# A change to a kernel

A Trainium2 kernel in Tile for eight cores. Each change is traced through the code before it is run; then its result is given, and at the end why.

## The inputs

From the reference program:

~~~python
kernel_name = 'mk_seq_preln_d1_jaxref_r8_d4477a'
~~~

The reference program's inputs, by name, type and shape, before any split over the cores:

~~~text
L0_attn_x: bfloat16 [1, 2048, 256]
L0_attn_Wq: bfloat16 [256, 2048]
L0_attn_Wk: bfloat16 [256, 512]
L0_attn_Wv: bfloat16 [256, 512]
L0_attn_Wo: bfloat16 [2048, 256]
L0_attn_gq: bfloat16 [128]
L0_attn_gk: bfloat16 [128]
L0_ffn_gate_w: bfloat16 [704, 256]
L0_ffn_up_w: bfloat16 [704, 256]
L0_ffn_down_w: bfloat16 [256, 704]
L0_ffn_gate_s: bfloat16 [704]
L0_ffn_up_s: bfloat16 [704]
L0_ffn_down_s: bfloat16 [256]
~~~

## The kernel

This version passes the check below.

~~~python
from contextlib import ExitStack
import concourse.bass as bass
import concourse.tile as tile
from concourse import mybir
BF = mybir.dt.bfloat16
F32 = mybir.dt.float32
ACT = mybir.ActivationFunctionType
OP = mybir.AluOpType
ET = mybir.EngineType
AX = mybir.AxisListType
GROUPS = [list(range(8))]
EPS_LN = 1e-5
EPS_RMS = 1e-6
NT = 16
SCALE = 128.0 ** -0.5
LO, HI = 1e-25, 1e25
SMAX = 70.0
PIECES = [list(range(8)), [8, 9, 10, 11, 12], [13, 14, 15]]
CHUNKS = list(range(8))
BIAS = 0
AHEAD = 1
POST_PR = [450, 5000, 4000]
LAT = {"SP": 100, "PE": 210, "ACT": 190, "DVE": 180, "POOL": 100, "EV": 0}
class Sched:
    def __init__(self, limits):
        self.limits, self.ops, self.direct = limits, [], False
    def add(self, engs, fn, deps=(), pr=0, acq=(), rel=(), use=()):
        if self.direct:
            fn(next(iter(engs)))
            return None
        if not isinstance(engs, dict):
            engs = {engs[0]: engs[1]}
        locks = {k for _, k in acq} | set(rel) | set(use)
        self.ops.append((engs, fn, [d for d in deps if d is not None], pr, acq, rel, locks))
        return len(self.ops) - 1
    def run(self):
        ops = self.ops
        n = len(ops)
        start, end, eng_of = [None] * n, [None] * n, [None] * n
        slots = {p: [0.0] * k for p, k in self.limits.items()}
        pending, held = {}, {}
        for i, op in enumerate(ops):
            for key in op[5]:
                pending.setdefault(key, set()).add(i)
        left = [len(op[2]) for op in ops]
        users = [[] for _ in ops]
        for i, op in enumerate(ops):
            for d in op[2]:
                users[d].append(i)
        avail = {i for i in range(n) if left[i] == 0}
        free, lock = {}, {}
        order = []
        while avail:
            cand = []
            for i in avail:
                engs, _, deps, pr, acq, _, locks = ops[i]
                t0 = 0.0
                for pool, _key in acq:
                    if not slots[pool]:
                        t0 = None
                        break
                    t0 = max(t0, min(slots[pool]))
                if t0 is None:
                    continue
                best = None
                for e, cost in engs.items():
                    t = max(t0, free.get(e, 0.0)) if e != "EV" else t0
                    for d in deps:
                        de = eng_of[d]
                        lat = (0 if e in ("PE", "POOL") else 50) if de == e else LAT[de]
                        t = max(t, end[d] + lat)
                    for key in locks:
                        if key in lock and lock[key][1] != e:
                            t = max(t, lock[key][0] + LAT[lock[key][1]])
                    score = t + cost + (BIAS if e == "ACT" and t > 8000 else 0)
                    if best is None or score < best[3]:
                        best = (t, e, cost, score)
                cand.append((best[0], pr, i, best[1], best[2]))
            assert cand, "no operation can run"
            first = min(cand)
            pick = min((c for c in cand if c[3] == first[3] and c[0] <= first[0] + 60), key=lambda c: (c[1], c[0], c[2]))
            t, _, i, e, cost = pick
            start[i], end[i], eng_of[i] = t, t + cost, e
            free[e] = end[i]
            for key in ops[i][6]:
                lock[key] = (end[i], e)
            avail.remove(i)
            order.append((t, len(order), i))
            for pool, key in ops[i][4]:
                slots[pool].remove(min(slots[pool]))
                held.setdefault(key, []).append(pool)
            for key in ops[i][5]:
                pending[key].discard(i)
                if not pending[key]:
                    done = max(end[j] for j, op in enumerate(ops) if key in op[5]) + LAT[e]
                    for pool in held.pop(key):
                        slots[pool].append(done)
            for j in users[i]:
                left[j] -= 1
                if left[j] == 0:
                    avail.add(j)
        assert len(order) == n
        for _, _, i in sorted(order):
            ops[i][1](eng_of[i])
def dve(n, psum=True, mode=1):
    return ((62 if psum else 66) + n / mode) / 0.96
def act(n, psum=True):
    return n / 1.2 + (51 if psum else 93)
def pe(n, k=1):
    return k * (n / 1.95 + 3)
def input_shard_spec():
    cores = ("core_a", "core_b", "hbm")
    return {
        "L0_attn_x": (None, cores),
        "L0_attn_Wq": (None, cores),
        "L0_attn_Wk": (None, ("core_a", "core_b")),
        "L0_attn_Wv": (None, ("core_a", "core_b")),
    }
def kernel(tc, ins, outs):
    nc = tc.nc
    x = ins["L0_attn_x"]
    out = outs[0]
    sc = Sched({"b": 6, "s": 3, "m": 5, "p": 10, "sqk": 3, "sq": 4, "qn": 2, "o0": 1, "o1": 1})
    add = sc.add
    def move(eng, dst, src):
        if eng == "ACT":
            nc.scalar.copy(dst, src)
        else:
            nc.vector.tensor_copy(dst, src)
    def flex(n, psum=True, mode=1):
        return {"DVE": dve(n, psum, mode), "ACT": act(n, psum)}
    with ExitStack() as ctx:
        const = ctx.enter_context(tc.sbuf_pool(name="const", bufs=1))
        work = ctx.enter_context(tc.sbuf_pool(name="work", bufs=3))
        pwork = ctx.enter_context(tc.sbuf_pool(name="pwork", bufs=10))
        psB = ctx.enter_context(tc.psum_pool(name="psB", bufs=6))
        psO = ctx.enter_context(tc.psum_pool(name="psO", bufs=1))
        ident = const.tile([128, 128], BF, name="ident")
        nc.gpsimd.memset(ident[:], 0.0)
        nc.gpsimd.affine_select(out=ident[:], in_=ident[:], compare_op=OP.not_equal, fill=1.0, base=0,
                                pattern=[[-1, 128]], channel_multiplier=1)
        xs = const.tile([128, 2, 256], BF, name="xs")
        xv = x[0].rearrange("(t p) c -> p t c", p=128)
        xT = const.tile([128, NT, 256], BF, name="xT")
        xst = const.tile([32, 8, 256], BF, name="xst")
        wq = const.tile([128, 2, 2, 128], BF, name="wq")
        wv = const.tile([128, 2, 128], BF, name="wv")
        wk = const.tile([128, 2, 128], BF, name="wk")
        gvec = const.tile([128, 2], BF, name="gvec")
        for t in range(2):
            nc.sync.dma_start(xs[:, t, :], xv[:, t, :])
        nc.scalar.dma_start(wk[:], ins["L0_attn_Wk"].rearrange("(c p) d -> p c d", p=128))
        nc.sync.dma_start(wq[:, :, 0:2, :], ins["L0_attn_Wq"].rearrange("(c p) (h d) -> p c h d", p=128, d=128))
        nc.scalar.dma_start(wv[:], ins["L0_attn_Wv"].rearrange("(c p) d -> p c d", p=128))
        nc.scalar.dma_start(gvec[:, 0:1], ins["L0_attn_gq"].rearrange("(p o) -> p o", o=1))
        nc.scalar.dma_start(gvec[:, 1:2], ins["L0_attn_gk"].rearrange("(p o) -> p o", o=1))
        graw = const.tile([128, 6, 256], BF, name="graw")
        uraw = const.tile([128, 6, 256], BF, name="uraw")
        draw = const.tile([128, 2, 768], BF, name="draw")
        grow = const.tile([128, 768], BF, name="grow")
        urow = const.tile([128, 768], BF, name="urow")
        drow = const.tile([128, 256], BF, name="drow")
        wo = const.tile([128, 16, 256], BF, name="wo")
        nc.vector.memset(draw[:, :, 704:768], 0.0)
        for dst, row in ((graw, grow), (uraw, urow)):
            nc.vector.memset(dst[64:128, 5, :], 0.0)
            nc.vector.memset(row[:, 704:768], 0.0)
        def load_gate(w, dst, row):
            W = ins[f"L0_ffn_{w}_w"]
            nc.sync.dma_start(dst[:, 0:5, :], W[0:640, :].rearrange("(t p) c -> p t c", p=128))
            nc.sync.dma_start(dst[0:64, 5, :], W[640:704, :])
            nc.sync.dma_start(row[:, 0:704], ins[f"L0_ffn_{w}_s"][:].unsqueeze(0).to_broadcast([128, 704]))
        def load_rest(e):
            load_gate("up", uraw, urow)
            nc.sync.dma_start(draw[:, :, 0:704], ins["L0_ffn_down_w"].rearrange("(c p) i -> p c i", p=128))
            nc.sync.dma_start(drow[:], ins["L0_ffn_down_s"][:].unsqueeze(0).to_broadcast([128, 256]))
            nc.sync.dma_start(wo[:], ins["L0_attn_Wo"].rearrange("(k p) c -> p k c", p=128))
        load_gate("gate", graw, grow)
        def load_own(dst, tiles):
            for k, t in enumerate(tiles):
                nc.sync.dma_start(dst[16 * k : 16 * k + 16, :], xst[16 * (t % 2) : 16 * (t % 2) + 16, t // 2, :])
        xown = [const.tile([16 * len(tiles), 256], BF, name=f"xown{i}") for i, tiles in enumerate(PIECES)]
        def event(t):
            return add(("EV", t), lambda e: None)
        ev_x = [event(2400), event(2600)]
        ev_w = event(4500)
        ev_g = event(5000)
        ev_f = [event(5500)]
        mhalf = const.tile([128, 16], F32, name="mhalf")
        nc.gpsimd.memset(mhalf[:], -0.5)
        tri = const.tile([128, 128], BF, name="tri")
        nc.gpsimd.memset(tri[:], 1.0)
        nc.gpsimd.affine_select(out=tri[:], in_=tri[:], compare_op=OP.is_ge, fill=0.0, base=0, pattern=[[1, 128]], channel_multiplier=-1)
        ones = const.tile([128, 1], BF, name="ones")
        nc.gpsimd.memset(ones[:], 1.0)
        g2 = const.tile([128, 1], F32, name="g2")
        kg = const.tile([128, 2], BF, name="kg")
        nc.gpsimd.memset(kg[:, 0:1], 1.0)
        qT = const.tile([128, NT, 2, 128], BF, name="qT")
        kT = const.tile([128, NT * 128], BF, name="kT")
        rall = const.tile([128, NT, 2], F32, name="rall")
        ka = const.tile([128, NT], F32, name="ka")
        ssall = const.tile([128, NT, 4], F32, name="ssall")
        vx = const.tile([128, NT, 130], BF, name="vx")
        nc.gpsimd.memset(vx[:, :, 128:129], 1.0)
        rk = [const.tile([128, 2, 3], F32, name=f"rk{u}") for u in range(8)]
        def gains(e):
            nc.vector.tensor_tensor(g2[:], gvec[:, 0:1], gvec[:, 1:2], OP.mult)
            nc.vector.scalar_tensor_tensor(kg[:, 1:2], g2[:], 128.0 / SMAX ** 2, g2[:], OP.mult, OP.mult)
        o_g = add(("DVE", 140), gains, [ev_g], pr=-4000)
        done_q, done_k, done_v = {}, {}, {}
        def exchange(src, dst, stream):
            with tc.collective(replica_groups=GROUPS, shared_outs=[dst], sems=1, stream=stream) as cc:
                inc = cc.remote_dma_broadcast_einops(dst, src, remote_sem=cc.sems[0], rearrange="R (S a) t c -> S (t a) R c")
                cc.wait_inc(cc.sems[0], inc, acquire=[dst])
        ev_t, sent = [], []
        cx = {}
        def open_x(e):
            cx["stack"] = ExitStack()
            cx["cc"] = cx["stack"].enter_context(
                tc.collective(replica_groups=GROUPS, shared_outs=[xT[:, 0:8, :], xT[:, 8:16, :], xst[:]], sems=3, stream="x"))
        add(("POOL", 100), open_x, [], -9999)
        def send_own(e):
            cc = cx["cc"]
            inc = cc.remote_dma_broadcast_einops(xst[:], xs[:], remote_sem=cc.sems[2], rearrange="R (S a) t c -> S (t a) R c")
            cc.wait_inc(cc.sems[2], inc, acquire=[xst[:]])
            cx["stack"].close()
            for xo, tiles in zip(xown, PIECES):
                load_own(xo, tiles)
        def norm_own(t):
            pr = -9000 + t
            mv = const.tile([128, 2], F32, name=f"mvx{t}")
            r1 = const.tile([128, 1], F32, name=f"rx{t}")
            xc = const.tile([128, 256], BF, name=f"xc{t}")
            xo = const.tile([128, 2, 128], BF, name=f"xo{t}")
            d = {}
            def f(e):
                st = work.tile([128, 6], F32, name="st")
                nc.vector.bn_stats(st[:], xs[:, t, :])
                nc.vector.bn_aggr(mv[:], st[:])
                nc.vector.tensor_scalar(r1[:], mv[:, 1:2], EPS_LN, None, OP.add)
            o = add(("DVE", 580), f, [ev_x[t]], pr)
            def f(e):
                nc.gpsimd.tensor_tensor(r1[:], r1[:], mhalf[:, 0:1], OP.pow)
            o = add(("POOL", 505), f, [o], pr)
            def f(e):
                nc.vector.tensor_scalar(xc[:], xs[:, t, :], mv[:, 0:1], r1[:], OP.subtract, OP.mult)
            o = add(("DVE", 256), f, [o], pr)
            def f(e):
                d["x"] = psB.tile([128, 2, 128], BF, name="b")
                for c in range(2):
                    nc.tensor.transpose(d["x"][:, c, :], xc[:, 128 * c : 128 * c + 128], ident[:])
            o = add(("PE", 215), f, [o], pr, acq=[("b", f"x{t}"), ("m", f"x{t}")])
            o = add(("DVE", 200), lambda e: nc.vector.tensor_copy(xo[:], d["x"][:]), [o], pr, rel=[f"x{t}"])
            def f(e):
                dst = xT[:, 8 * t : 8 * t + 8, :]
                cc = cx["cc"]
                inc = cc.remote_dma_broadcast_einops(dst, xo[:].rearrange("p c n -> p (c n)"), remote_sem=cc.sems[t],
                                                     repeat="R p f -> S p R f")
                cc.wait_inc(cc.sems[t], inc, acquire=[dst])
            o = add(("POOL", 100), f, [o] + sent, pr)
            sent.append(o)
            ev_t.append(add(("EV", 1500 if t else 2200), lambda e: None, [o] + ev_t))
        def prep(u):
            pr = -3000 + 100 * u if u < 2 else 100 * (u - AHEAD) - 50
            accum = u < 2
            ss = ssall[:, 2 * u : 2 * u + 2, :]
            d = {}
            def xt(i, c):
                return xT[:, 8 * i + u, 128 * c : 128 * c + 128]
            def proj_kv(e):
                d["k"] = psB.tile([128, 512], F32, name="b")
                for i in range(2):
                    for c in range(2):
                        nc.tensor.matmul(d["k"][:, 128 * i : 128 * i + 128], lhsT=wk[:, c, :], rhs=xt(i, c), start=c == 0, stop=c == 1)
                for i in range(2):
                    for c in range(2):
                        nc.tensor.matmul(d["k"][:, 256 + 128 * i : 384 + 128 * i], lhsT=xt(i, c), rhs=wv[:, c, :], start=c == 0, stop=c == 1)
            def proj_q(i):
                def f(e):
                    if i == 0:
                        d["Q"] = psB.tile([128, 4, 128], F32, name="b")
                    for c in range(2):
                        nc.tensor.matmul(d["Q"][:, 2 * i : 2 * i + 2, :], lhsT=xt(i, c), rhs=wq[:, c], start=c == 0, stop=c == 1)
                return f
            ku = kT[:, 256 * u : 256 * u + 256]
            def evict_k(e):
                move(e, ku, d["k"][:, 0:256])
            def evict_v(e):
                move(e, vx[:, 2 * u : 2 * u + 2, 0:128], d["k"][:, 256:512].rearrange("p (i q) -> p i q", i=2))
            def square_k(e):
                d["sqk"] = pwork.tile([128, 256], BF, name="sqk", bufs=3)
                (nc.vector if e == "DVE" else nc.gpsimd).tensor_tensor(d["sqk"][:], ku, ku, OP.mult)
            def sum_k(e):
                d["n"] = psB.tile([128, 2, 2], F32, name="b")
                for i in range(2):
                    nc.tensor.matmul(d["n"][:, i, :], lhsT=d["sqk"][:, 128 * i : 128 * i + 128], rhs=kg[:],
                                     start=True, stop=True, skip_group_check=True)
            def bound_k(e):
                kk = d["n"]
                a = ka[:, 2 * u : 2 * u + 2]
                nc.vector.tensor_scalar(a, kk[:, :, 0], 128.0 * EPS_RMS, None, OP.add)
                nc.vector.tensor_tensor(ss[:, :, 0], a, kk[:, :, 1], OP.max)
            def square_q(i):
                def f(e):
                    if i == 0 or accum:
                        d["sq", i] = pwork.tile([128, 4, 128], BF, name="sq", bufs=4)
                    if accum:
                        for h in range(2):
                            nc.scalar.activation(d["sq", i][:, h], d["Q"][:, 2 * i + h, :], ACT.Square, scale=SCALE, accum_out=ss[:, i, h + 1 : h + 2])
                    else:
                        nc.scalar.activation(d["sq", 0][:], d["Q"][:], ACT.Square, scale=SCALE)
                return f
            def sum_q(e):
                nc.vector.tensor_reduce(ss[:, :, 1:3], d["sq", 0][:].rearrange("p (i j) q -> p i j q", i=2), AX.X, OP.add)
            def eps_q(e):
                nc.vector.tensor_scalar(ss[:, :, 1:3], ss[:, :, 1:3], EPS_RMS, None, OP.add)
            def power(e):
                m = mhalf[:, 0:6].rearrange("p (i j) -> p i j", i=2)
                nc.gpsimd.tensor_tensor(rk[u][:, :, 0:3], ss[:, :, 0:3], m, OP.pow)
            def norm(e):
                d["qn"] = pwork.tile([128, 4, 128], BF, name="qn", bufs=2)
                nc.vector.tensor_tensor(d["qn"][:].rearrange("p (i j) q -> p i j q", i=2), d["Q"][:].rearrange("p (i j) q -> p i j q", i=2),
                                        rk[u][:, :, 1:3].unsqueeze(3).to_broadcast([128, 2, 2, 128]), OP.mult)
            def tr_q(e):
                d["q"] = psB.tile([128, 4, 128], BF, name="b")
                for j in range(4):
                    nc.tensor.transpose(d["q"][:, j, :], d["qn"][:, j, :], ident[:])
            def evict_q(e):
                dst = qT[:, 2 * u : 2 * u + 2].rearrange("p t h q -> p (t h q)")
                src = d["q"][:].rearrange("p j q -> p (j q)")
                if e == "ACT":
                    nc.scalar.activation(dst, src, ACT.Copy, scale=g2[:])
                else:
                    nc.vector.tensor_scalar(dst, src, g2[:], None, OP.mult)
            K = lambda name: f"{name}{u}"
            if u == 0:
                p0 = add(("PE", pe(256, 2)), proj_q(0), [ev_t[0], ev_w], pr, acq=[("b", K("Q")), ("m", K("Q"))])
                pk = add(("PE", pe(128, 8)), proj_kv, ev_t + [ev_w], pr, acq=[("b", K("k")), ("m", K("k"))])
            else:
                pk = add(("PE", pe(128, 8)), proj_kv, ev_t + [ev_w], pr, acq=[("b", K("k")), ("m", K("k"))])
                p0 = add(("PE", pe(256, 2)), proj_q(0), [pk], pr, acq=[("b", K("Q")), ("m", K("Q"))])
            p1 = add(("PE", pe(256, 2)), proj_q(1), [ev_t[1], p0], pr, use=[K("Q")])
            ek = add(flex(256), evict_k, [pk], pr, rel=[K("k")])
            ev = add(flex(256), evict_v, [pk], pr + 4, rel=[K("k")])
            if accum:
                r = [add(("ACT", 2 * (act(128) + 93)), square_q(i), [p1 if i or u else p0], pr, acq=[("sq", K(f"sq{i}"))], rel=[K(f"sq{i}")], use=[K("Q")])
                     for i in range(2)]
            else:
                o = add(("ACT", act(512)), square_q(0), [p1], pr, acq=[("sq", K("sq"))], use=[K("Q")])
                r = [add(("DVE", dve(512, False)), sum_q, [o], pr, rel=[K("sq")])]
            qk = add(("DVE", dve(256, False, 2)), square_k, [ek], pr + 2, acq=[("sqk", K("sqk"))])
            sk = add(("PE", 60), sum_k, [qk, o_g], pr, acq=[("b", K("n")), ("m", K("n"))], rel=[K("sqk")])
            bk = add(("DVE", 190), bound_k, [sk], pr, rel=[K("n")])
            r = add(("DVE", 70), eps_q, r, pr)
            pw = add(("POOL", 1310), power, [r, bk], pr)
            nn = add(("DVE", dve(512)), norm, [pw, p1], pr, acq=[("qn", K("qn"))], rel=[K("Q")])
            tq = add(("PE", pe(128, 4)), tr_q, [nn], pr, acq=[("b", K("t")), ("m", K("t"))], rel=[K("qn")])
            cq = add({"DVE": dve(512, mode=2) + 61, "ACT": act(512) + 93}, evict_q, [tq, o_g], pr, rel=[K("t")])
            done_q[u], done_k[u], done_v[u] = cq, [ek, pw], [ev, ev]
        osb = [const.tile([128, len(t), 256], BF, name=f"osb{i}") for i, t in enumerate(PIECES)]
        where = {t: (i, k) for i, ts in enumerate(PIECES) for k, t in enumerate(ts)}
        evicted = {}
        last = {"s": None, "o0": None, "o1": None}
        def attend(ci, c):
            pr = 100 * ci
            pts, ot = {}, {}
            def score(kt, n, st):
                def f(e):
                    st["s"] = psB.tile([128, 512], F32, name="b")
                    rq = qT[:, 2 * c + 2 - n : 2 * c + 2].rearrange("p t h q -> p (t h q)")
                    nc.tensor.matmul(st["s"][:, 0 : 256 * n], lhsT=kT[:, 128 * kt : 128 * kt + 128], rhs=rq, start=True, stop=True)
                return f
            def expo(kt, n, st):
                def f(e):
                    st["p"] = pwork.tile([128, 512], BF, name="pt")
                    nc.scalar.activation(st["p"][:, 0 : 256 * n], st["s"][:, 0 : 256 * n], ACT.Exp, scale=rk[kt // 2][:, kt % 2, 0:1])
                return f
            def mask(st):
                def f(e):
                    dg = st["p"][:, 0:256].rearrange("p (h q) -> p h q", h=2)
                    if e == "DVE":
                        nc.vector.tensor_tensor(dg, dg, tri[:].unsqueeze(1).to_broadcast([128, 2, 128]), OP.mult)
                        return
                    nc.gpsimd.affine_select(out=dg, in_=dg, compare_op=OP.is_ge, fill=0.0, base=0,
                                            pattern=[[0, 2], [1, 128]], channel_multiplier=-1)
                return f
            def pv(kt, qt, n, st, first, final):
                def f(e):
                    if first:
                        ot[qt] = psO.tile([128, 2, 256], F32, name=f"o{qt}")
                    off = 256 * qt if n == 2 else 0
                    for h in range(2):
                        nc.tensor.matmul(ot[qt][:, h, 0:129], lhsT=st["p"][:, off + 128 * h : off + 128 * h + 128], rhs=vx[:, kt, 0:129],
                                         start=first and h == 0, stop=final and h == 1, skip_group_check=True)
                return f
            def evict(qt):
                def f(e):
                    r = rall[:, 2 * c + qt, :]
                    nc.vector.reciprocal(r, ot[qt][:, :, 128])
                    i, k = where[2 * c + qt]
                    dst = osb[i][:, k, :].rearrange("p (h d) -> p h d", h=2)
                    nc.vector.tensor_tensor(dst, ot[qt][:, :, 0:128], r.unsqueeze(2).to_broadcast([128, 2, 128]), OP.mult)
                return f
            dg = 2 * c
            sorder = ([0] if c else []) + [dg, dg + 1] + list(range(1, dg))
            early = list(range(min(4, dg)))
            porder = [early + [dg] + list(range(4, dg)), early + [dg, dg + 1] + list(range(4, dg))]
            ready = {}
            for kt in sorder:
                n = 1 if kt == dg + 1 else 2
                st = {}
                pts[kt] = (n, st)
                key = f"s{c}_{kt}"
                o = add(("PE", pe(256 * n)), score(kt, n, st), [done_q[c], done_k[kt // 2][0], last["s"]], pr, acq=[("b", key), ("s", key)])
                last["s"] = o
                o = add(("ACT", act(256 * n) + 93), expo(kt, n, st), [o, done_k[kt // 2][1]], pr, acq=[("p", "p" + key)], rel=[key])
                if kt >= dg:
                    o = add({"DVE": dve(256, False, 2), "POOL": 352}, mask(st), [o], pr - 3500)
                ready[kt] = o
            for qt in range(2):
                po = porder[qt]
                for j, kt in enumerate(po):
                    n, st = pts[kt]
                    o = add(("PE", pe(129, 2)), pv(kt, qt, n, st, j == 0, j == len(po) - 1), [ready[kt], done_v[kt // 2][kt % 2], last[f"o{qt}"]],
                            pr + 1 + qt, acq=[(f"o{qt}", f"o{c}_{qt}")] if j == 0 else [], rel=[f"ps{c}_{kt}"])
                    last[f"o{qt}"] = o
                evicted[2 * c + qt] = add(("DVE", 430), evict(qt), [o], -5000, rel=[f"o{c}_{qt}"])
        gT = const.tile([128, 2, 768], BF, name="gT")
        uT = const.tile([128, 2, 768], BF, name="uT")
        dT = const.tile([128, 6, 256], BF, name="dT")
        o_w = []
        def weights():
            pr = 3000
            for raw, row, T in ((graw, grow, gT), (uraw, urow, uT)):
                for c in range(2):
                    d = {}
                    def f(e, raw=raw, c=c, d=d):
                        d["p"] = psB.tile([128, 768], BF, name="b")
                        for t in range(6):
                            nc.tensor.transpose(d["p"][:, 128 * t : 128 * t + 128], raw[:, t, 128 * c : 128 * c + 128], ident[:])
                    def g(e, row=row, T=T, c=c, d=d):
                        nc.vector.tensor_tensor(T[:, c, :], d["p"][:], row[:], OP.mult)
                    key = f"w{len(o_w)}"
                    o = add(("PE", pe(128, 6)), f, [ev_f[0 if raw is graw else 1]], pr, acq=[("b", key), ("m", key)])
                    o_w.append(add(("DVE", dve(768)), g, [o], pr, rel=[key]))
            for c in range(2):
                d = {}
                def f(e, c=c, d=d):
                    d["p"] = psB.tile([128, 6, 128], BF, name="b")
                    for t in range(6):
                        nc.tensor.transpose(d["p"][:, t, :], draw[:, c, 128 * t : 128 * t + 128], ident[:])
                def g(e, c=c, d=d):
                    nc.vector.tensor_tensor(dT[:, :, 128 * c : 128 * c + 128], d["p"][:],
                                            drow[:, 128 * c : 128 * c + 128].unsqueeze(1).to_broadcast([128, 6, 128]), OP.mult)
                key = f"w{len(o_w)}"
                o = add(("PE", pe(128, 6)), f, [ev_f[2]], pr, acq=[("b", key), ("m", key)])
                o_w.append(add(("DVE", dve(768)), g, [o], pr, rel=[key]))
        def post(i, tiles, rcv, xo, arrived, pr):
            n = 16 * len(tiles)
            K = lambda name: f"{name}_{i}"
            fin = work.tile([128, len(tiles), 256], BF, name="pT" if i == "f" else f"fin{i}", bufs=1)
            oT = work.tile([128, 16, n], BF, name="p" if i == "f" else f"oT{i}", bufs=1)
            x2 = work.tile([n, 256], F32, name=f"x2{i}", bufs=1)
            xn = work.tile([n, 256], BF, name=f"xn{i}", bufs=1)
            xnT = work.tile([128, 2, n], BF, name=f"xnT{i}", bufs=1)
            hT = work.tile([128, 6, n], BF, name=f"hT{i}", bufs=1)
            y = work.tile([n, 256], BF, name=f"y{i}", bufs=1)
            th = work.tile([128, 6, n], F32, name=f"th{i}", bufs=1)
            m2 = work.tile([n, 2], F32, name=f"m2{i}", bufs=1)
            r2 = work.tile([n, 1], F32, name=f"r2{i}", bufs=1)
            d = {}
            co = []
            for half in range(2):
                def f(e, half=half):
                    d[half] = psB.tile([128, 8, n], BF, name="b")
                    for k in range(8):
                        kk = 8 * half + k
                        nc.tensor.transpose(d[half][:, k, :], rcv[:, kk // 2, 128 * (kk % 2) : 128 * (kk % 2) + 128], ident[0:n, 0:n])
                def g(e, half=half):
                    move(e, oT[:, 8 * half : 8 * half + 8, :], d[half][:])
                key = K(f"oT{half}")
                o = add(("PE", pe(n, 8)), f, [arrived], pr, acq=[("b", key), ("m", key)])
                co.append(add(flex(8 * n, mode=2), g, [o], pr, rel=[key]))
            o = None
            for q in range(4):
                def f(e, q=q):
                    if q == 0:
                        d["y"] = psB.tile([n, 256], F32, name="b")
                    for k in range(4 * q, 4 * q + 4):
                        nc.tensor.matmul(d["y"][:], lhsT=oT[:, k, :], rhs=wo[:, k, :], start=k == 0, stop=k == 15)
                o = add(("PE", pe(256, 4)), f, [co[q // 2], o], pr, acq=[("b", K("y")), ("m", K("y"))] if q == 0 else [])
            def f(e):
                nc.vector.tensor_tensor(x2[:], d["y"][:], xo[:], OP.add)
            o_x2 = o = add(("DVE", dve(256)), f, [o], pr, rel=[K("y")])
            def f(e):
                st = work.tile([n, 6], F32, name="st2")
                nc.vector.bn_stats(st[:], x2[:])
                nc.vector.bn_aggr(m2[:], st[:])
                nc.vector.tensor_scalar(r2[:], m2[:, 1:2], EPS_LN, None, OP.add)
            o_bn = add(("DVE", 580), f, [o], pr)
            def f(e):
                nc.gpsimd.tensor_tensor(r2[:], r2[:], mhalf[0:n, 0:1], OP.pow)
            o = add(("POOL", 980), f, [o_bn], pr - 6000)
            def f(e):
                nc.vector.tensor_scalar(xn[:], x2[:], m2[:, 0:1], r2[:], OP.subtract, OP.mult)
            o = add(("DVE", 330), f, [o], pr)
            def f(e):
                d["t"] = psB.tile([128, 2, n], BF, name="b")
                for c in range(2):
                    nc.tensor.transpose(d["t"][:, c, :], xn[:, 128 * c : 128 * c + 128], ident[0:n, 0:n])
            o = add(("PE", pe(n, 2)), f, [o], pr, acq=[("b", K("t")), ("m", K("t"))])
            o_t = add(flex(2 * n, mode=2), lambda e: move(e, xnT[:], d["t"][:]), [o], pr, rel=[K("t")])
            hs = []
            for lo in (0, 3):
                def f(e, lo=lo, T=gT, nm="g"):
                    d[nm, lo] = psB.tile([128, 3, n], F32, name="b")
                    for t in range(lo, lo + 3):
                        for c in range(2):
                            nc.tensor.matmul(d[nm, lo][:, t - lo, :], lhsT=T[:, c, 128 * t : 128 * t + 128], rhs=xnT[:, c, :],
                                             start=c == 0, stop=c == 1)
                def h(e, lo=lo, f=f):
                    f(e, lo, uT, "u")
                og = add(("PE", pe(n, 6)), f, [o_t] + o_w, pr, acq=[("b", K(f"g{lo}")), ("m", K(f"g{lo}"))])
                ou = add(("PE", pe(n, 6)), h, [o_t] + o_w, pr, acq=[("b", K(f"u{lo}")), ("m", K(f"u{lo}"))])
                def f(e, lo=lo):
                    nc.scalar.activation(th[:, lo : lo + 3, :], d["g", lo][:], ACT.Tanh, scale=0.5)
                o1 = add(("ACT", act(3 * n)), f, [og], pr)
                def f(e, lo=lo):
                    nc.vector.scalar_tensor_tensor(th[:, lo : lo + 3, :], th[:, lo : lo + 3, :], 1.0, d["g", lo][:], OP.add, OP.mult)
                o2 = add(("DVE", dve(3 * n)), f, [o1], pr, rel=[K(f"g{lo}")])
                def f(e, lo=lo):
                    nc.vector.scalar_tensor_tensor(hT[:, lo : lo + 3, :], th[:, lo : lo + 3, :], 0.5, d["u", lo][:], OP.mult, OP.mult)
                hs.append(add(("DVE", dve(3 * n)), f, [o2, ou], pr, rel=[K(f"u{lo}")]))
            o = None
            for q in range(2):
                def f(e, q=q):
                    if q == 0:
                        d["d"] = psB.tile([n, 256], F32, name="b")
                    for t in range(3 * q, 3 * q + 3):
                        nc.tensor.matmul(d["d"][:], lhsT=hT[:, t, :], rhs=dT[:, t, :], start=t == 0, stop=t == 5)
                o = add(("PE", pe(256, 3)), f, [hs[q], o], pr, acq=[("b", K("d")), ("m", K("d"))] if q == 0 else [])
            def f(e):
                nc.vector.tensor_tensor(y[:], d["d"][:], x2[:], OP.add)
            o = add(("DVE", dve(256)), f, [o], pr, rel=[K("d")])
            def f(e):
                with tc.collective(replica_groups=GROUPS, shared_outs=[fin[:]], sems=1, stream=f"g{i}") as cc:
                    inc = cc.remote_dma_broadcast_einops(fin[:], y[:], remote_sem=cc.sems[0],
                                                         repeat="R (t a) c -> S (R a) t c", sizes={"a": 16})
                    cc.wait_inc(cc.sems[0], inc, acquire=[fin[:]])
                ov = out[0].rearrange("(t p) c -> p t c", p=128)
                k = 0
                while k < len(tiles):
                    e = k + 1
                    while e < len(tiles) and tiles[e] == tiles[e - 1] + 1:
                        e += 1
                    nc.sync.dma_start(ov[:, tiles[k] : tiles[k] + e - k, :], fin[:, k:e, :])
                    k = e
            o = add(("POOL", 100), f, [o], -9000)
            add(("EV", 3500 + 185 * len(tiles)), lambda e: None, [o])
        cnt = const.tile([128, NT * 3], F32, name="cnt")
        cnt1 = const.tile([128, 1], F32, name="cnt1")
        cntb = const.tile([128, 1], BF, name="cntb")
        mycnt = const.tile([1, 16], F32, name="mycnt")
        allcnt = const.tile([1, 8, 16], F32, name="allcnt")
        tot = const.tile([1, 1], F32, name="tot")
        bad = const.tile([1, 1], mybir.dt.int32, name="bad")
        def safety():
            rv = rall[:].rearrange("p t h -> p (t h)")
            c2 = cnt[:, 0 : 2 * NT]
            d = {}
            def f(e):
                nc.vector.tensor_scalar(c2, rv, LO, None, OP.is_ge)
                nc.vector.scalar_tensor_tensor(c2, rv, HI, c2, OP.is_le, OP.mult)
                nc.vector.tensor_tensor(cnt[:, 2 * NT : 3 * NT], ka[:], ssall[:, :, 0], OP.is_ge)
                nc.vector.tensor_reduce(cnt1[:], cnt[:], AX.X, OP.add)
                nc.vector.tensor_copy(cntb[:], cnt1[:])
            o = add(("DVE", 600), f, [evicted[t] for t in range(NT)], 9000)
            def f(e):
                d["c"] = psB.tile([1, 1], F32, name="b")
                nc.tensor.matmul(d["c"][:], lhsT=cntb[:], rhs=ones[:], start=True, stop=True)
            o = add(("PE", 60), f, [o], 9000, acq=[("b", "cnt"), ("m", "cnt")])
            def f(e):
                nc.vector.tensor_copy(mycnt[:], d["c"][:].to_broadcast([1, 16]))
            o = add(("DVE", 80), f, [o], 9000, rel=["cnt"])
            def f(e):
                with tc.collective(replica_groups=GROUPS, shared_outs=[allcnt[:]], sems=1, stream="flag") as cc:
                    inc = cc.remote_dma_broadcast_einops(allcnt[:], mycnt[:], remote_sem=cc.sems[0], repeat="R p f -> S p R f")
                    cc.wait_inc(cc.sems[0], inc, acquire=[allcnt[:]])
            o = add(("POOL", 100), f, [o], 9000)
            o = add(("EV", 4000), lambda e: None, [o])
            def f(e):
                nc.vector.tensor_reduce(tot[:], allcnt[:, :, 0], AX.X, OP.add)
                nc.vector.tensor_scalar(bad[:], tot[:], 8 * 128 * 3 * NT - 0.5, None, OP.is_le)
            add(("DVE", 150), f, [o], 9000)
        def fallback():
            sc.direct = True
            thr = const.tile([128, 1], F32, name="thr")
            kTn = const.tile([128, NT, 128], BF, name="kTn")
            one32 = const.tile([128, 128], F32, name="one32")
            rt = const.tile([128, NT], F32, name="rt")
            ofb = xT
            nc.gpsimd.tensor_tensor(rt[:], ka[:], mhalf[:], OP.pow)
            nc.vector.memset(thr[:], 0.0)
            nc.vector.memset(one32[:], 1.0)
            for t in range(NT):
                dg = work.tile([128, 128], F32, name="dg", bufs=1)
                nc.vector.tensor_scalar(dg[:], ident[:], rt[:, t : t + 1], None, OP.mult)
                ps = psB.tile([128, 128], F32, name="b")
                nc.tensor.matmul(ps[:], lhsT=one32[:], rhs=dg[:], start=True, stop=True)
                nc.vector.tensor_tensor(kTn[:, t, :], kT[:, 128 * t : 128 * t + 128], ps[:], OP.mult)
            with tc.For_i(0, NT, 1) as iv:
                msk = work.tile([128, NT * 128], BF, name="msk", bufs=1)
                iota = work.tile([128, NT * 128], F32, name="row", bufs=1)
                nc.gpsimd.iota(iota[:], [[1, NT * 128]], base=0, channel_multiplier=-1, allow_small_or_imprecise_dtypes=True)
                nc.vector.tensor_scalar(msk[:], iota[:], thr[:], -1e30, OP.is_gt, OP.mult)
                nc.vector.tensor_scalar(thr[:], thr[:], 128.0, None, OP.add)
                for h in range(2):
                    row = work.tile([128, NT * 128], F32, name="row", bufs=1)
                    for j in range(4):
                        s = psB.tile([128, 512], F32, name="b")
                        sl = slice(512 * j, 512 * j + 512)
                        nc.tensor.matmul(s[:], lhsT=qT[:, bass.ds(iv, 1), h, :], rhs=kTn[:, 4 * j : 4 * j + 4, :], start=True, stop=True)
                        nc.vector.tensor_tensor(row[:, sl], s[:], msk[:, sl], OP.add)
                    mx = work.tile([128, 1], F32, name="mx")
                    l = work.tile([128, 1], F32, name="l")
                    nc.vector.tensor_reduce(mx[:], row[:], AX.X, OP.max)
                    nc.vector.tensor_scalar(mx[:], mx[:], -1.0, None, OP.mult)
                    p = work.tile([128, NT, 128], BF, name="p", bufs=1)
                    nc.scalar.activation(p[:].rearrange("p t k -> p (t k)"), row[:], ACT.Exp, bias=mx[:], accum_out=l[:])
                    nc.vector.reciprocal(l[:], l[:])
                    pT = work.tile([128, NT, 128], BF, name="pT", bufs=1)
                    for a in (0, 8):
                        ps = psB.tile([128, 8, 128], BF, name="b")
                        for t in range(8):
                            nc.tensor.transpose(ps[:, t, :], p[:, a + t, :], ident[:])
                        nc.vector.tensor_copy(pT[:, a : a + 8, :], ps[:])
                    o = psO.tile([128, 128], F32, name="o0")
                    for t in range(NT):
                        nc.tensor.matmul(o[:], lhsT=pT[:, t, :], rhs=vx[:, t, 0:128], start=t == 0, stop=t == NT - 1)
                    nc.vector.tensor_scalar(ofb[:, bass.ds(iv, 1), 128 * h : 128 * h + 128], o[:].unsqueeze(1), l[:], None, OP.mult)
            for i in range(2):
                tiles = list(range(8 * i, 8 * i + 8))
                xo = work.tile([128, 256], BF, name="xfb", bufs=1)
                load_own(xo, tiles)
                rc = work.tile([128, 8, 256], BF, name="rcf", bufs=1)
                exchange(ofb[:, 8 * i : 8 * i + 8, :], rc[:], "fb")
                post("f", tiles, rc, xo, None, 0)
        rcv = [const.tile([16 * len(t), 8, 256], BF, name=f"rcv{i}") for i, t in enumerate(PIECES)]
        for t in range(2):
            norm_own(t)
        def gate(e):
            nc.vector.memset(uraw[:, 0, 0:1], 0.0)
        o = add(("DVE", 60), gate, [sent[1]], -9000)
        o = add(("SP", 100), load_rest, [o])
        ev_f.extend([add(("EV", 3700), lambda e: None, [o, ev_t[1]]), add(("EV", 5000), lambda e: None, [o, ev_t[1]])])
        add(("POOL", 100), send_own, [o], -9000)
        for u in range(8):
            prep(u)
        weights()
        for ci, c in enumerate(CHUNKS):
            attend(ci, c)
        for i, tiles in enumerate(PIECES):
            o = add(("POOL", 100), lambda e, i=i: exchange(osb[i][:], rcv[i][:], f"a{i}"), [evicted[t] for t in tiles], -9000)
            o = add(("EV", 800 + 185 * len(tiles)), lambda e: None, [o])
            post(i, tiles, rcv[i], xown[i], o, POST_PR[i])
        safety()
        with tc.manual_schedule(engines={ET.PE, ET.Activation, ET.DVE, ET.Pool, ET.SP}):
            sc.run()
        with tc.manual_schedule():
            flag = nc.values_load(bad[0:1, 0:1], min_val=0, max_val=1)
            with tc.If(flag != 0):
                fallback()
~~~

## The check

Each version is built for the chip and then run in the instruction-level simulator with its race detector on. The run must end, and the outputs must be finite and agree with the reference within bounds. A version can fail by a data race, a semaphore race, a deadlock, NaN or inf, wrong values, a read of memory that it has not written, or a refusal by the build. The simulator fills memory that was never written with NaN and refuses most reads of bytes that still belong to an earlier tile. Tile gives a tile its slot at its first write; tiles of one tag take their slots in the order in which the code first writes them, while other ready work may be reordered; a deadlock over slots is found when the kernel is built. The race detector takes semaphore waits and drains, with what follows from them, as order. Queue order serves between TensorE's matmuls and transposes, except in the row-tile case below; on another engine it does not order a compute instruction's write after an earlier compute instruction's read, whatever the distance. It also counts as data races, when nothing orders them, two engines on one PSUM bank and 32-partition quadrant, reads included; two matmuls from different row tiles of one tiling mode into one bank and quadrant; and two Pool instructions in which different Q7 cores both read or both write the same 16 partitions, the cores being counted from each operand's start partition. A wait on an engine's compute instruction covers its earlier compute instructions. Most reads of SBUF or PSUM bytes last written under another tensor's name are refused, padding included.

## Change 1, to the kernel above

~~~diff
--- before.py
+++ after.py
@@ -115,6 +115,12 @@
         "L0_attn_Wq": (None, cores),
         "L0_attn_Wk": (None, ("core_a", "core_b")),
         "L0_attn_Wv": (None, ("core_a", "core_b")),
+        "L0_ffn_gate_w": (cores, None),
+        "L0_ffn_up_w": (cores, None),
+        "L0_ffn_down_w": (cores, None),
+        "L0_ffn_gate_s": (cores,),
+        "L0_ffn_up_s": (cores,),
+        "L0_ffn_down_s": (cores,),
     }
 def kernel(tc, ins, outs):
     nc = tc.nc
@@ -154,28 +160,23 @@
         nc.scalar.dma_start(wv[:], ins["L0_attn_Wv"].rearrange("(c p) d -> p c d", p=128))
         nc.scalar.dma_start(gvec[:, 0:1], ins["L0_attn_gq"].rearrange("(p o) -> p o", o=1))
         nc.scalar.dma_start(gvec[:, 1:2], ins["L0_attn_gk"].rearrange("(p o) -> p o", o=1))
-        graw = const.tile([128, 6, 256], BF, name="graw")
-        uraw = const.tile([128, 6, 256], BF, name="uraw")
-        draw = const.tile([128, 2, 768], BF, name="draw")
-        grow = const.tile([128, 768], BF, name="grow")
-        urow = const.tile([128, 768], BF, name="urow")
-        drow = const.tile([128, 256], BF, name="drow")
+        graw = const.tile([88, 2, 256], BF, name="graw")
+        draw = const.tile([32, 8, 96], BF, name="draw")
+        srow = const.tile([88, 3], BF, name="srow")
+        sf = const.tile([88, 3], F32, name="sf")
+        wmine = const.tile([128, 576], BF, name="wmine")
+        wall = const.tile([128, 8, 576], BF, name="wall")
         wo = const.tile([128, 16, 256], BF, name="wo")
-        nc.vector.memset(draw[:, :, 704:768], 0.0)
-        for dst, row in ((graw, grow), (uraw, urow)):
-            nc.vector.memset(dst[64:128, 5, :], 0.0)
-            nc.vector.memset(row[:, 704:768], 0.0)
-        def load_gate(w, dst, row):
-            W = ins[f"L0_ffn_{w}_w"]
-            nc.sync.dma_start(dst[:, 0:5, :], W[0:640, :].rearrange("(t p) c -> p t c", p=128))
-            nc.sync.dma_start(dst[0:64, 5, :], W[640:704, :])
-            nc.sync.dma_start(row[:, 0:704], ins[f"L0_ffn_{w}_s"][:].unsqueeze(0).to_broadcast([128, 704]))
-        def load_rest(e):
-            load_gate("up", uraw, urow)
-            nc.sync.dma_start(draw[:, :, 0:704], ins["L0_ffn_down_w"].rearrange("(c p) i -> p c i", p=128))
-            nc.sync.dma_start(drow[:], ins["L0_ffn_down_s"][:].unsqueeze(0).to_broadcast([128, 256]))
+        nc.vector.memset(srow[:], 0.0)
+        nc.vector.memset(draw[:, :, 88:96], 0.0)
+        nc.vector.memset(wmine[:, 0:384].rearrange("p (m j) -> p m j", j=96)[:, :, 88:96], 0.0)
+        for k, w in enumerate(("gate", "up")):
+            nc.scalar.dma_start(graw[:, k, :], ins[f"L0_ffn_{w}_w"][:, :])
+            nc.scalar.dma_start(srow[:, k : k + 1], ins[f"L0_ffn_{w}_s"].rearrange("(p o) -> p o", o=1))
+        nc.scalar.dma_start(draw[:, :, 0:88], ins["L0_ffn_down_w"].rearrange("p (r j) -> p r j", j=88))
+        nc.scalar.dma_start(srow[0:32, 2:3], ins["L0_ffn_down_s"].rearrange("(p o) -> p o", o=1))
+        def load_wo(e):
             nc.sync.dma_start(wo[:], ins["L0_attn_Wo"].rearrange("(k p) c -> p k c", p=128))
-        load_gate("gate", graw, grow)
         def load_own(dst, tiles):
             for k, t in enumerate(tiles):
                 nc.sync.dma_start(dst[16 * k : 16 * k + 16, :], xst[16 * (t % 2) : 16 * (t % 2) + 16, t // 2, :])
@@ -185,7 +186,7 @@
         ev_x = [event(2400), event(2600)]
         ev_w = event(4500)
         ev_g = event(5000)
-        ev_f = [event(5500)]
+        ev_f = event(5000)
         mhalf = const.tile([128, 16], F32, name="mhalf")
         nc.gpsimd.memset(mhalf[:], -0.5)
         tri = const.tile([128, 128], BF, name="tri")
@@ -218,12 +219,16 @@
         def open_x(e):
             cx["stack"] = ExitStack()
             cx["cc"] = cx["stack"].enter_context(
-                tc.collective(replica_groups=GROUPS, shared_outs=[xT[:, 0:8, :], xT[:, 8:16, :], xst[:]], sems=3, stream="x"))
+                tc.collective(replica_groups=GROUPS, shared_outs=[xT[:, 0:8, :], xT[:, 8:16, :], xst[:], wall[:]], sems=4, stream="x"))
         add(("POOL", 100), open_x, [], -9999)
         def send_own(e):
             cc = cx["cc"]
             inc = cc.remote_dma_broadcast_einops(xst[:], xs[:], remote_sem=cc.sems[2], rearrange="R (S a) t c -> S (t a) R c")
             cc.wait_inc(cc.sems[2], inc, acquire=[xst[:]])
+        def send_w(e):
+            cc = cx["cc"]
+            inc = cc.remote_dma_broadcast_einops(wall[:], wmine[:], remote_sem=cc.sems[3], repeat="R p f -> S p R f")
+            cc.wait_inc(cc.sems[3], inc, acquire=[wall[:]])
             cx["stack"].close()
             for xo, tiles in zip(xown, PIECES):
                 load_own(xo, tiles)
@@ -426,36 +431,30 @@
                             pr + 1 + qt, acq=[(f"o{qt}", f"o{c}_{qt}")] if j == 0 else [], rel=[f"ps{c}_{kt}"])
                     last[f"o{qt}"] = o
                 evicted[2 * c + qt] = add(("DVE", 430), evict(qt), [o], -5000, rel=[f"o{c}_{qt}"])
-        gT = const.tile([128, 2, 768], BF, name="gT")
-        uT = const.tile([128, 2, 768], BF, name="uT")
-        dT = const.tile([128, 6, 256], BF, name="dT")
         o_w = []
+        def wblock(m, t):
+            return wall[:, :, 96 * m + 16 * t : 96 * m + 16 * t + 16]
         def weights():
-            pr = 3000
-            for raw, row, T in ((graw, grow, gT), (uraw, urow, uT)):
-                for c in range(2):
-                    d = {}
-                    def f(e, raw=raw, c=c, d=d):
-                        d["p"] = psB.tile([128, 768], BF, name="b")
-                        for t in range(6):
-                            nc.tensor.transpose(d["p"][:, 128 * t : 128 * t + 128], raw[:, t, 128 * c : 128 * c + 128], ident[:])
-                    def g(e, row=row, T=T, c=c, d=d):
-                        nc.vector.tensor_tensor(T[:, c, :], d["p"][:], row[:], OP.mult)
-                    key = f"w{len(o_w)}"
-                    o = add(("PE", pe(128, 6)), f, [ev_f[0 if raw is graw else 1]], pr, acq=[("b", key), ("m", key)])
-                    o_w.append(add(("DVE", dve(768)), g, [o], pr, rel=[key]))
-            for c in range(2):
-                d = {}
-                def f(e, c=c, d=d):
-                    d["p"] = psB.tile([128, 6, 128], BF, name="b")
-                    for t in range(6):
-                        nc.tensor.transpose(d["p"][:, t, :], draw[:, c, 128 * t : 128 * t + 128], ident[:])
-                def g(e, c=c, d=d):
-                    nc.vector.tensor_tensor(dT[:, :, 128 * c : 128 * c + 128], d["p"][:],
-                                            drow[:, 128 * c : 128 * c + 128].unsqueeze(1).to_broadcast([128, 6, 128]), OP.mult)
-                key = f"w{len(o_w)}"
-                o = add(("PE", pe(128, 6)), f, [ev_f[2]], pr, acq=[("b", key), ("m", key)])
-                o_w.append(add(("DVE", dve(768)), g, [o], pr, rel=[key]))
+            pr = -8000
+            d = {}
+            def f(e):
+                nc.scalar.copy(sf[:], srow[:])
+                for k in range(2):
+                    nc.scalar.activation(graw[:, k, :], graw[:, k, :], ACT.Copy, scale=sf[:, k : k + 1])
+                nc.scalar.activation(draw[:, :, 0:88], draw[:, :, 0:88], ACT.Copy, scale=sf[0:32, 2:3])
+            o = add(("ACT", 1800), f, [ev_f], pr)
+            def f(e):
+                d["w"] = psB.tile([128, 576], BF, name="b")
+                for m in range(4):
+                    nc.tensor.transpose(d["w"][:, 96 * m : 96 * m + 88], graw[:, m // 2, 128 * (m % 2) : 128 * (m % 2) + 128], ident[0:88, 0:88])
+                for t in range(6):
+                    nc.tensor.transpose(d["w"][:, 384 + 32 * t : 416 + 32 * t], draw[:, :, 16 * t : 16 * t + 16], ident[0:32, 0:32])
+            o = add(("PE", 300), f, [o], pr, acq=[("b", "w"), ("m", "w")])
+            def f(e):
+                g = lambda w: w[:, 0:384].rearrange("p (m j) -> p m j", j=96)[:, :, 0:88]
+                nc.scalar.copy(g(wmine), g(d["w"]))
+                nc.scalar.copy(wmine[:, 384:576], d["w"][:, 384:576])
+            return add(("ACT", 600), f, [o], pr, rel=["w"])
         def post(i, tiles, rcv, xo, arrived, pr):
             n = 16 * len(tiles)
             K = lambda name: f"{name}_{i}"
@@ -483,13 +482,31 @@
                 o = add(("PE", pe(n, 8)), f, [arrived], pr, acq=[("b", key), ("m", key)])
                 co.append(add(flex(8 * n, mode=2), g, [o], pr, rel=[key]))
             o = None
-            for q in range(4):
-                def f(e, q=q):
-                    if q == 0:
-                        d["y"] = psB.tile([n, 256], F32, name="b")
-                    for k in range(4 * q, 4 * q + 4):
-                        nc.tensor.matmul(d["y"][:], lhsT=oT[:, k, :], rhs=wo[:, k, :], start=k == 0, stop=k == 15)
-                o = add(("PE", pe(256, 4)), f, [co[q // 2], o], pr, acq=[("b", K("y")), ("m", K("y"))] if q == 0 else [])
+            if n == 128:
+                for q in range(4):
+                    def f(e, q=q):
+                        if q == 0:
+                            d["y"] = psB.tile([n, 256], F32, name="b")
+                        for k in range(4 * q, 4 * q + 4):
+                            nc.tensor.matmul(d["y"][:], lhsT=oT[:, k, :], rhs=wo[:, k, :], start=k == 0, stop=k == 15)
+                    o = add(("PE", pe(256, 4)), f, [co[q // 2], o], pr, acq=[("b", K("y")), ("m", K("y"))] if q == 0 else [])
+            else:
+                yT = work.tile([128, 2, n], BF, name=f"yT{i}", bufs=1)
+                for q in range(2):
+                    def f(e, q=q):
+                        if q == 0:
+                            d["Y"] = psB.tile([128, 2, n], F32, name="b")
+                        for c in range(2):
+                            for k in range(8 * q, 8 * q + 8):
+                                nc.tensor.matmul(d["Y"][:, c, :], lhsT=wo[:, k, 128 * c : 128 * c + 128], rhs=oT[:, k, :],
+                                                 start=k == 0 and c == 0, stop=k == 15 and c == 1, skip_group_check=True)
+                    o = add(("PE", pe(n, 16)), f, [co[q], o], pr, acq=[("b", K("Y")), ("m", K("Y"))] if q == 0 else [])
+                o = add(flex(2 * n), lambda e: move(e, yT[:], d["Y"][:]), [o], pr, rel=[K("Y")])
+                def f(e):
+                    d["y"] = psB.tile([n, 256], BF, name="b")
+                    for c in range(2):
+                        nc.tensor.transpose(d["y"][:, 128 * c : 128 * c + 128], yT[:, c, :], ident[:])
+                o = add(("PE", pe(128, 2)), f, [o], pr, acq=[("b", K("y")), ("m", K("y"))])
             def f(e):
                 nc.vector.tensor_tensor(x2[:], d["y"][:], xo[:], OP.add)
             o_x2 = o = add(("DVE", dve(256)), f, [o], pr, rel=[K("y")])
@@ -513,14 +530,14 @@
             o_t = add(flex(2 * n, mode=2), lambda e: move(e, xnT[:], d["t"][:]), [o], pr, rel=[K("t")])
             hs = []
             for lo in (0, 3):
-                def f(e, lo=lo, T=gT, nm="g"):
+                def f(e, lo=lo, m=0, nm="g"):
                     d[nm, lo] = psB.tile([128, 3, n], F32, name="b")
                     for t in range(lo, lo + 3):
                         for c in range(2):
-                            nc.tensor.matmul(d[nm, lo][:, t - lo, :], lhsT=T[:, c, 128 * t : 128 * t + 128], rhs=xnT[:, c, :],
+                            nc.tensor.matmul(d[nm, lo][:, t - lo, :], lhsT=wblock(m + c, t), rhs=xnT[:, c, :],
                                              start=c == 0, stop=c == 1)
                 def h(e, lo=lo, f=f):
-                    f(e, lo, uT, "u")
+                    f(e, lo, 2, "u")
                 og = add(("PE", pe(n, 6)), f, [o_t] + o_w, pr, acq=[("b", K(f"g{lo}")), ("m", K(f"g{lo}"))])
                 ou = add(("PE", pe(n, 6)), h, [o_t] + o_w, pr, acq=[("b", K(f"u{lo}")), ("m", K(f"u{lo}"))])
                 def f(e, lo=lo):
@@ -538,7 +555,7 @@
                     if q == 0:
                         d["d"] = psB.tile([n, 256], F32, name="b")
                     for t in range(3 * q, 3 * q + 3):
-                        nc.tensor.matmul(d["d"][:], lhsT=hT[:, t, :], rhs=dT[:, t, :], start=t == 0, stop=t == 5)
+                        nc.tensor.matmul(d["d"][:], lhsT=hT[:, t, :], rhs=wall[:, :, 384 + 32 * t : 416 + 32 * t], start=t == 0, stop=t == 5)
                 o = add(("PE", pe(256, 3)), f, [hs[q], o], pr, acq=[("b", K("d")), ("m", K("d"))] if q == 0 else [])
             def f(e):
                 nc.vector.tensor_tensor(y[:], d["d"][:], x2[:], OP.add)
@@ -650,14 +667,15 @@
         for t in range(2):
             norm_own(t)
         def gate(e):
-            nc.vector.memset(uraw[:, 0, 0:1], 0.0)
-        o = add(("DVE", 60), gate, [sent[1]], -9000)
-        o = add(("SP", 100), load_rest, [o])
-        ev_f.extend([add(("EV", 3700), lambda e: None, [o, ev_t[1]]), add(("EV", 5000), lambda e: None, [o, ev_t[1]])])
-        add(("POOL", 100), send_own, [o], -9000)
+            nc.vector.memset(wo[:, 0, 0:1], 0.0)
+        own = weights()
+        o = add(("POOL", 100), send_own, [sent[1]], -9000)
+        o = add(("POOL", 100), send_w, [o, own], -9000)
+        o_w.append(add(("EV", 5500), lambda e: None, [o]))
+        o = add(("DVE", 60), gate, [o], -9000)
+        add(("SP", 100), load_wo, [o])
         for u in range(8):
             prep(u)
-        weights()
         for ci, c in enumerate(CHUNKS):
             attend(ci, c)
         for i, tiles in enumerate(PIECES):
~~~

### Trace

1. The diff, hunk by hunk.
 - `input_shard_spec` shards six FFN inputs eight ways on dim 0.
 - Setup drops `uraw`, `grow`, `urow`, `drow`. It shrinks `graw` to [88,2,256] and `draw` to [32,8,96], adds `srow`, `sf`, `wmine`, `wall`, and issues FFN loads from ACT.
 - `ev_f` becomes a single event.
 - `open_x` takes `wall[:]` and a fourth semaphore. `send_own` is split, and `send_w` closes the stack.
 - `gT`, `uT`, `dT` go. `weights()` becomes scale, transpose, evict, with PSUM tag "b".
 - `post` gets a transposed output projection for n != 128 (`yT`, `d["Y"]`).
 - Gate, up and down matmuls read `wall`.
 - The tail reorders calls, and `gate` now memsets `wo`.

2. Shard shapes. 704/8 = 88 rows of gate and up fit `graw[:, k, :]` as [88,256]. 256/8 = 32 rows of down give [32,704], and "p (r j) -> p r j" with j=88 gives [32,8,88], which fits `draw[:, :, 0:88]`. The scales are 88, 88 and 32 long, matching `srow[:, k : k + 1]` and `srow[0:32, 2:3]`. The shapes agree.

3. First writes. `srow` is zeroed whole, then three DMAs overwrite columns; Tile orders the overlap. `draw` pads 88:96 are zeroed and 0:88 are loaded. `wmine` pads 88:96 of four groups are zeroed. ACT writes 0:88 of each group and 384:576, so all 576 columns have a writer before the broadcast. `sf` is written by `nc.scalar.copy(sf[:], srow[:])` from a fully written [88,3]; row 32 and beyond of column 2 holds zero.

4. Scaling. Three in-place ACT activations take `sf[:, k : k + 1]` and `sf[0:32, 2:3]` as F32 [P,1] scales on matching partitions. The same-engine dependency through `sf` is covered by Tile's generated semaphores. `draw` pads stay zero.

5. Transposes into `d["w"]`, 576 bf16 = 1152 bytes, one bank. m=0: `graw[:,0,0:128]` is [88,128], giving [128,88] at columns 0:88. m=3: `graw[:,1,128:256]` lands at 288:376. t=0: `draw[:, :, 0:16]` is [32,8,16], giving [128,32] at 384:416. t=5 gives 544:576. Counts 88 and 32 are even and starts are multiples of 4 bytes, so the paired 16-bit writing that the Trainium skill's PSUM page describes leaves neighbours intact. Do K=88 and K=32 writes to one bank count as different row tiles? All start at partition 0, so every K=32 transpose is at the same row position and the others are in another mode. The race is not met.

6. Is the PSUM gap 88:96 read? `g` slices `[:, :, 0:88]` of each 96 and the second copy takes 384:576, fully written. No unwritten byte is read.

7. A three-dimensional transpose input: would it be refused? It is the stationary side. The running code already gives a 3-D stationary, `qT[:, bass.ds(iv, 1), h, :]`, and 3-D moving operands with a 2-D output in `kTn[:, 4 * j : 4 * j + 4, :]`. The pattern here has one partition dim and two element steps, which an operand can encode. Nothing printed shows a shape check in `transpose` that would refuse it; a small doubt remains.

8. Index agreement. Column of `wblock(m,t)` is 16r+jj over source core r and j=16t+jj, so `hT[:, t, :]` has partition 16r+jj. Core r' transposed its down rows as [16r+jj, 32], stored at `wall[:, r', 384+32t:...]`. As rhs the free index is 32r'+p, the true output column, 256 in all. Both sides use one permutation. Pads j=88..95, met only at t=5, give g=0 and u=0, so tanh(0)=0 and h=0. Gate uses m=0,1 and up m=2,3; `h` passes `f(e, lo, 2, "u")` in the right positions.

9. Broadcast. `repeat="R p f -> S p R f"` from [128,576] to `wall` [128,8,576] has the form of the `xo` to `xT` send. `wall` has no local writer; its readiness is part of `open_x`, and `wait_inc(cc.sems[3], inc, acquire=[wall[:]])` precedes the matmuls. `cc.sems[3]` is in range of `sems=4` and carries one stream. No other send in this collective increments it, and the wait takes the whole count `inc` that the broadcast returns, so no semaphore race is traced.

10. The stack now closes later. Formerly `send_own` closed soon after `sent[1]`; now `send_w` follows about 2700 units of weight work after event 5000, so prep's reads of `xT` can be emitted inside the context. Is that a read without order? Each `xT` half has its own wait with `acquire=[dst]`, emitted before the reads, and `xst` has its own before `load_own`. What leaving the context adds is not printed. Could another collective open first? Exchange a0 needs eight attended tiles, far beyond in the model. No failure can be traced.

11. Deadlock. `send_w` depends on `send_own` and `own`; `own` depends only on `ev_f`, local DMAs and one PSUM slot. No core's send needs another core's weights. Key "w" takes one b and one m and releases at ACT's eviction. "Y" acquires at q=0 and releases at `move`, then "y" acquires, so at most one of the two is held. No cycle arises.

12. Transposed projection, n=80 and 48. `d["Y"]` is 2*80*4 = 640 bytes, one bank. k=0,c=0 starts and clears the bank's bits over four quadrants. k=0,c=1 has start False, finds clear bits and overwrites, as the PSUM rules in the Trainium skill state. k=8..15 then add to both halves. The last has stop; `skip_group_check` is set. No reader comes between, since `move` depends on q=1. `wo` block [128,128] times `oT` [128,n] is the transpose; two transposes give [n,256] bf16, each [n,128]. `x2` takes one PSUM input plus `xo`. The extra bf16 rounding of y is small beside bf16 data. In fallback n=128 keeps the old form.

13. `gate` and `load_wo`. The memset of `wo[:, 0, 0:1]` precedes the DMA over the same bytes and Tile orders the overlap; the reads come in `post`, emitted later. The removed `load_rest` carried nothing else now needed. `load_own` remains, after the `xst` wait.

14. Space shrinks: about 22 KB goes and about 13 KB comes.

15. Forecast. No fault is certain or traced. The riskiest new access is the strided read of `wall` by `wblock`, closed by the `wait_inc` on `cc.sems[3]` with `acquire=[wall[:]]` and by the matched 16r+jj order. Residual doubt rests on the late stack close and the 3-D transpose operand. A pass is expected.

Verdict before the run: it passes the check (chance of passing: 77 in 100).

### Result

The version was refused by the build.

~~~text
AssertionError: matmul: the stationary operand (lhsT) lowers to [[768, 32], [96, 8], [1, 16]], which must be a [K, M] pattern with exactly one free dimension (got 3 dims including the partition dim); slice or rearrange lhsT so its free dims merge (the compiler back end: "RHS AP can only have one free dimension")
~~~

## Trying a fix

The message refuses a stationary operand [[768, 32], [96, 8], [1, 16]]: 32 partitions of 768 elements, then two free dims. That is `draw[:, :, 16 * t : 16 * t + 16]`, the data side of the second transpose in `weights()`, since `draw` has rows of 8*96 = 768. Eight runs of 16 lie 96 apart and cannot merge. Step 7 named this operand but let it through. `wblock` has the same slip: its `wall` slice lowers to [[4608, 128], [576, 8], [1, 16]] and is `lhsT` of the gate and up matmuls. A repair has to give both operands 128 adjacent columns in the order 16r+jj. For `draw` the scaling activation can write a packed tile. The broadcast leaves core r's block whole, so gate and up need a local copy after arrival. Moving operands may keep two free dims, as `kTn` does, so the down slice stays.

~~~diff
--- before.py
+++ after.py
@@ -167,4 +167,6 @@
         wmine = const.tile([128, 576], BF, name="wmine")
         wall = const.tile([128, 8, 576], BF, name="wall")
+        dpack = const.tile([32, 6, 128], BF, name="dpack")
+        wpack = const.tile([128, 24, 128], BF, name="wpack")
         wo = const.tile([128, 16, 256], BF, name="wo")
         nc.vector.memset(srow[:], 0.0)
@@ -434,5 +436,5 @@
         o_w = []
         def wblock(m, t):
-            return wall[:, :, 96 * m + 16 * t : 96 * m + 16 * t + 16]
+            return wpack[:, 6 * m + t, :]
         def weights():
             pr = -8000
@@ -442,5 +444,7 @@
                 for k in range(2):
                     nc.scalar.activation(graw[:, k, :], graw[:, k, :], ACT.Copy, scale=sf[:, k : k + 1])
-                nc.scalar.activation(draw[:, :, 0:88], draw[:, :, 0:88], ACT.Copy, scale=sf[0:32, 2:3])
+                for t in range(6):
+                    nc.scalar.activation(dpack[:, t, :].rearrange("p (r j) -> p r j", j=16), draw[:, :, 16 * t : 16 * t + 16],
+                                         ACT.Copy, scale=sf[0:32, 2:3])
             o = add(("ACT", 1800), f, [ev_f], pr)
             def f(e):
@@ -449,5 +453,5 @@
                     nc.tensor.transpose(d["w"][:, 96 * m : 96 * m + 88], graw[:, m // 2, 128 * (m % 2) : 128 * (m % 2) + 128], ident[0:88, 0:88])
                 for t in range(6):
-                    nc.tensor.transpose(d["w"][:, 384 + 32 * t : 416 + 32 * t], draw[:, :, 16 * t : 16 * t + 16], ident[0:32, 0:32])
+                    nc.tensor.transpose(d["w"][:, 384 + 32 * t : 416 + 32 * t], dpack[:, t, :], ident[0:32, 0:32])
             o = add(("PE", 300), f, [o], pr, acq=[("b", "w"), ("m", "w")])
             def f(e):
@@ -672,5 +676,9 @@
         o = add(("POOL", 100), send_own, [sent[1]], -9000)
         o = add(("POOL", 100), send_w, [o, own], -9000)
-        o_w.append(add(("EV", 5500), lambda e: None, [o]))
+        ev_wall = add(("EV", 5500), lambda e: None, [o])
+        for r in range(8):
+            def pack(e, r=r):
+                move(e, wpack[:, :, 16 * r : 16 * r + 16], wall[:, r, 0:384].rearrange("p (b j) -> p b j", j=16))
+            o_w.append(add(flex(384, False, 2), pack, [ev_wall], 3000))
         o = add(("DVE", 60), gate, [o], -9000)
         add(("SP", 100), load_wo, [o])
~~~

Each stationary operand becomes one run of 128 adjacent elements. Block b = 6m+t of `wpack` takes 16 columns from each core, so the order 16r+jj still matches the down rows. Pads are zeroed before they are copied. The two tiles add 1.5 KiB and 6 KiB per partition, less than the change freed. The copies wait for `wall` through `acquire`, after every core's own send in its program. The main risk is a later fault that the build refusal hid. Chance of passing: 77 in 100.

The patched version passed the check.

The run confirms that both stationary operands now build and that the outputs agree with the reference, so the patch cures the fault for the check; the patched version was not run on a chip. No run tested the `dpack` hunk or the `wpack` hunk alone, and nothing showed the build refusing `wblock`. Given up is the direct read of `wall` by the gate and up matmuls: eight local copies now stand between.

Two statements before the run need correcting. The slice of `kTn` is contiguous and merges into one free dimension; what shows that a moving operand may keep two is the down slice of `wall`, which stayed as it was and passed. The message asks the stationary operand for one free dimension, not for adjacent columns, so the packed order 16r+jj and the local copies are this patch's choice and not the only repair that the rule allows.

## Why change 1 failed

The deciding rule comes from the message: a stationary operand must keep exactly one free dimension after its free dimensions are merged. A transpose's data input counts as one. Before the change both places met the rule, since `draw[:, c, 128 * t : 128 * t + 128]` and `T[:, c, 128 * t : 128 * t + 128]` were each one run of 128 adjacent elements.

On a chip. The build refuses this version, so no program exists and nothing reaches a chip.

The trace in hindsight. Step 7 stood at the fault and closed it wrongly. It leaned on `qT[:, bass.ds(iv, 1), h, :]` as "a 3-D stationary". That slice has a dimension of size 1 and `h` fixed, so one free dimension of 128 remains. The other example, `kTn[:, 4 * j : 4 * j + 4, :]`, is a moving operand and is also contiguous. No stationary operand of the passing kernel keeps two free dimensions that do not merge.

The step also took the general access pattern as permission: the Trainium skill's SBUF page gives operands several element steps, while the message allows the stationary side one. Step 8 matched the order 16r+jj on both sides, and the patched version keeps that order and passes, but the step never tested `wblock` as an operand. Step 15 called that read closed by a wait. Step 14's sum holds: 22016 bytes go, and about 13.5 thousand come, `yT` included. The patched version adds 7680 more and still takes less than before the change.

To carry over. When a change replaces a contiguous weight block with a gathered slice, lower each `lhsT` and each transpose input to [step, count] pairs and merge them. Outside the DoubleRow modes, more than one free dimension left on the stationary side is refused at build.
